# A change to a kernel

A Trainium2 kernel in raw Bass. Each change is traced through the code before it is run; then its result is given, and at the end why.

## The inputs

From the reference program:

~~~python
kernel_name = 'mk_pixart_seq_d4_seqx_r4_d05e4d'
~~~

The reference program's inputs, by name, type and shape:

~~~text
x: float32 [2, 1024, 256]
ctx_1024: float32 [2, 64, 256]
cond_1024: float32 [2, 256]
L0_xcond_Wq: float32 [256, 256]
L0_xcond_bq: float32 [256]
L0_xcond_Wkv: float32 [256, 512]
L0_xcond_bkv: float32 [512]
L0_xcond_Wp: float32 [256, 256]
L0_xcond_bp: float32 [256]
L0_xcond_Wss_q: float32 [256, 512]
L0_xcond_bss_q: float32 [512]
L0_xcond_Wss_kv: float32 [256, 512]
L0_xcond_bss_kv: float32 [512]
L1_xcond_ln_gamma: float32 [256]
L1_xcond_ln_beta: float32 [256]
L1_xcond_Wq: float32 [256, 256]
L1_xcond_Wk: float32 [256, 256]
L1_xcond_Wv: float32 [256, 256]
L1_xcond_router_W: float32 [768, 3]
L1_xcond_router_b: float32 [3]
L1_xcond_e_w1: float32 [3, 768, 512]
L1_xcond_e_b1: float32 [3, 512]
L1_xcond_e_w2: float32 [3, 512, 256]
L1_xcond_e_b2: float32 [3, 256]
L1_xcond_gate_w1: float32 [768, 256]
L1_xcond_gate_b1: float32 [256]
L1_xcond_gate_w2: float32 [256, 256]
L1_xcond_gate_b2: float32 [256]
L1_xcond_out_w: float32 [256, 256]
L1_xcond_out_b: float32 [256]
L2_xcond_W_mod: float32 [256, 1536]
L2_xcond_b_mod: float32 [1536]
L2_xcond_W_qkv: float32 [256, 768]
L2_xcond_b_qkv: float32 [768]
L2_xcond_W_proj: float32 [256, 256]
L2_xcond_b_proj: float32 [256]
L2_xcond_W_qc: float32 [256, 256]
L2_xcond_b_qc: float32 [256]
L2_xcond_W_kvc: float32 [256, 512]
L2_xcond_b_kvc: float32 [512]
L2_xcond_W_cproj: float32 [256, 256]
L2_xcond_b_cproj: float32 [256]
L2_xcond_W_mlp1: float32 [256, 1024]
L2_xcond_b_mlp1: float32 [1024]
L2_xcond_W_mlp2: float32 [1024, 256]
L2_xcond_b_mlp2: float32 [256]
L3_xcond_w_ada: float32 [256, 2304]
L3_xcond_b_ada: float32 [2304]
L3_xcond_w_qkv: float32 [256, 768]
L3_xcond_b_qkv: float32 [768]
L3_xcond_w_so: float32 [256, 256]
L3_xcond_b_so: float32 [256]
L3_xcond_w_q: float32 [256, 256]
L3_xcond_b_q: float32 [256]
L3_xcond_w_kv: float32 [256, 512]
L3_xcond_b_kv: float32 [512]
L3_xcond_w_co: float32 [256, 256]
L3_xcond_b_co: float32 [256]
L3_xcond_w_m1: float32 [256, 2048]
L3_xcond_b_m1: float32 [2048]
L3_xcond_w_m2: float32 [1024, 256]
L3_xcond_b_m2: float32 [256]
~~~

## The kernel

This version passes the check below. Parts that the changes do not touch are left out, as marked.

~~~python
from contextlib import ExitStack
import numpy as np
import concourse.bass as bass
import concourse.mybir as mybir
F32 = mybir.dt.float32
F32R = mybir.dt.float32r
ALU = mybir.AluOpType
ACT = mybir.ActivationFunctionType
X = mybir.AxisListType.X
P = 128
D = 256
KC = D // P
B = 2
L = 1024
T = L // P
NB = 2
TB = T // NB
BLK = TB * P
H = 16
HD = D // H
# ... lines 21 to 23 left out
E = 3
RH = 512
MC = E * RH // P
# ... lines 27 to 30 left out
QK_SCALE = float(HD) ** -0.5
# ... lines 32 to 44 left out
C_BQ2, C_BK2, C_BQC, C_BKC, C_BCP, C_BM1 = 76, 78, 80, 82, 84, 86
C_BQ3, C_BK3, C_BQ3C, C_BK3C, C_BM13 = 94, 96, 98, 100, 102
C_COND = 118
# ... lines 48 to 60 stand in the diff
        base = (nc.sbuf_base + 63) // 64 * 64
        top = [base]
        def at(name, shape, dt, offset):
            return nc.alloc_sbuf_tensor_at(name, shape, dt, offset=offset)
        def keep(name, shape, dt=F32):
            size = int(np.prod(shape[1:])) * 4
            o = top[0]
            top[0] = o + (size + 31) // 32 * 32
            return at(name, shape, dt, o)
        def region(size):
            o = top[0]
            top[0] += size
            return o
        def sem(name):
            return es.enter_context(nc.semaphore(name))
        ident = keep("ident", [P, P])
# ... lines 77 to 84 stand in the diff
        vb2 = keep("vb2", [P, D])
        vb3 = keep("vb3", [P, D])
        rb = keep("rb", [P, E])
        colT = keep("colT", [P, N_COL])
        mod2 = keep("mod2", [P, B, N_MC])
# ... lines 90 to 93 left out
        vw2 = keep("vw2", [P, B, N_VW])
        rc2 = keep("rc2", [P, B, E])
        mod = keep("mod", [P, N_MC])
        v_ctx = keep("v_ctx", [P, 3, HC, 32])
        kw = keep("kw", [P, KC, S + E])
# ... lines 99 to 105 stand in the diff
        mv = keep("mv", [P, NB, TB, 2])
# ... lines 107 to 114 stand in the diff
        rm = keep("rm", [P, NB, TB])
        RA = region(40 * 1024 + 64)
        RC1 = region(34 * 1024)
        RC2 = region(24 * 1024)
        RF = region(48 * 1024)
        assert top[0] <= nc.sbuf_usable_end, (top[0], nc.sbuf_usable_end)
        K1 = 1024
# ... lines 122 to 170 left out
        gT = at("gT", [P, NB, KC, BLK], F32, RC2 + 12 * K1)
        g1 = [at("g1_0", [P, KC, BLK], F32, RC2 + 20 * K1), at("g1_1", [P, KC, BLK], F32, RF + 44 * K1)]
        p1 = at("p1", [P, NB, TB, 2, S], F32, RF + 24 * K1)
        pT = at("pT", [E, NB, BLK], F32, RF + 28 * K1)
        p_bc = at("p_bc", [P, NB, E, BLK], F32, RF + 32 * K1)
        rT = [at("rT_0", [P, KC, BLK], F32, RF + 44 * K1), at("rT_1", [P, KC, BLK], F32, RC2 + 20 * K1)]
        qx = at("qx", [P, 4, L], F32R, RA)
        kx = at("kx", [P, 4, L], F32R, RA + 16 * K1)
        dense = [at(n, [P, L], F32R, o) for n, o in (("q_hi", RC2 + 8 * K1), ("q_lo", RA + 32 * K1),
                                                     ("k_hi", RC2), ("k_lo", RC2 + 4 * K1))]
        v2 = at("v2", [P, T, H * VS + HD], F32, RC2 + 12 * K1)
# ... lines 182 to 188 stand in the diff
        gelu = at("gelu", [P, 4, BLK], F32, RA + 32 * K1)
        gelus = [at("gelu_hi", [P, 4, BLK], F32R, RF + 16 * K1), at("gelu_lo", [P, 4, BLK], F32R, RF + 40 * K1)]
        gate3 = [at("gate3_0", [P, 4, BLK], F32, RA), at("gate3_1", [P, 4, BLK], F32, RF + 16 * K1)]
        up3 = [at("up3_0", [P, 4, BLK], F32, RA + 8 * K1), at("up3_1", [P, 4, BLK], F32, RF + 24 * K1)]
        taken = at("taken", [P, 2, H * S], F32, RA + 16 * K1)
# ... lines 194 to 196 left out
        ps = es.enter_context(nc.psum_tensor("ps", [P, 8, 512], F32))
        consts_ld, ident_ld, rows_ld, ctx_ld = sem("consts_ld"), sem("ident_ld"), sem("rows_ld"), sem("ctx_ld")
        s_mod_ld, s_kv_ld, s_l1_ld, rc1_ld = sem("s_mod_ld"), sem("s_kv_ld"), sem("s_l1_ld"), sem("rc1_ld")
        ra_ld, rc2_ld, out_stored = sem("ra_ld"), sem("rc2_ld"), [sem("out_stored0"), sem("out_stored1")]
        x_ld = [sem("x_ld0"), sem("x_ld1")]
        set_pe, set_act, set_dve, set_pool = sem("set_pe"), sem("set_act"), sem("set_dve"), sem("set_pool")
        mrow_done, mrow_copied = sem("mrow_done"), sem("mrow_copied")
        dve_step, ctx_var, ctx_rstd = sem("dve_step"), sem("ctx_var"), sem("ctx_rstd")
        begun = sem("begun")
        ve_ready, rstd_ready, xhat_ready = sem("ve_ready"), sem("rstd_ready"), sem("xhat_ready")
        ln_turned, hT_ready = sem("ln_turned"), sem("hT_ready")
        q_done, qT_ready = sem("q_done"), sem("qT_ready")
        kblk_ready, s_ready, s_read, p_exp, p_turned, pT_ready = (sem(n) for n in (
            "kblk_ready", "s_ready", "s_read", "p_exp", "p_turned", "pT_ready"))
        ts_ready, ts_read, top_marked, top_sub, top_exp, top_ready, tp_turned, tpT_ready, tpv_done, to_ready, to_turned, toT_ready = (sem(n) for n in (
            "ts_ready", "ts_read", "top_marked", "top_sub", "top_exp", "top_ready", "tp_turned", "tpT_ready", "tpv_done", "to_ready", "to_turned", "toT_ready"))
        pv_done, o_ready, o_turned, oT_ready = sem("pv_done"), sem("o_ready"), sem("o_turned"), sem("oT_ready")
        y_done, yT_ready, y_turned, x_final = sem("y_done"), sem("yT_ready"), sem("y_turned"), sem("x_final")
        p1s_done, p1_sub, p1_exp, p1_ready, p1_turned, p1T_hi, p1T_ready, vw_hi, vw_ready = (sem(n) for n in (
            "p1s_done", "p1_sub", "p1_exp", "p1_ready", "p1_turned", "p1T_hi", "p1T_ready", "vw_hi", "vw_ready"))
        lg_done, lg_sub, lg_exp, lg_ready, lg_turned, pT_made = (sem(n) for n in (
# ... lines 218 to 233 stand in the diff
        wk_ready, ws_ready, ws_read, wp_exp, wp_turned, wpT_ready, wpv_done, wo_ready = (sem(n) for n in (
            "wk_ready", "ws_ready", "ws_read", "wp_exp", "wp_turned", "wpT_ready", "wpv_done", "wo_ready"))
# ... lines 236 to 260 left out
        def _(sp):
            sp.dma_start(s_ctx[:, :], g["ctx_1024"].rearrange("b s d -> (b s) d")).then_inc(ctx_ld, 16)
            sp.dma_start(ident[:, :], g["c_ident"]).then_inc(ident_ld, 16)
# ... lines 264 to 269 left out
            for tile, name, part in ((s_gev, "L1_xcond_gate_w1", 1), (s_gan, "L1_xcond_gate_w1", 2),
                                     (s_rev, "L1_xcond_router_W", 1), (s_ran, "L1_xcond_router_W", 2)):
                sp.dma_start(tile[:, :, :], rows(g[name][part * D:(part + 1) * D, :])).then_inc(s_l1_ld, 16)
# ... lines 273 to 280 stand in the diff
                sp.dma_start(tile[:, :], g[name][a:z].unsqueeze(0).broadcast_to([P, z - a])).then_inc(consts_ld, 16)
            for i, name in enumerate(("L0_xcond_bkv", "L2_xcond_b_kvc", "L3_xcond_b_kv")):
                sp.dma_start(s_vb[:, i, :], g[name][D:2 * D].unsqueeze(0).broadcast_to([P, D])).then_inc(consts_ld, 16)
            sp.dma_start(b2[:, :], g["L1_xcond_e_b2"]).then_inc(consts_ld, 16)
# ... lines 285 to 293 left out
                sp.dma_start(kw[:, :, S:], rows(g["L1_xcond_router_W"][0:D, :])).then_inc(ra_ld, 16)
                sp.dma_start(w2[:, :, :], g["L1_xcond_e_w2"].rearrange("e (k p) n -> p (e k) n", p=P)).then_inc(ra_ld, 16)
            load_ra()
            def load_x0(b):
                sp.dma_start(x[:, 0:TB, :], g["x"][b, SHIFT:SHIFT + BLK, :].rearrange("(t p) d -> p t d", p=P)).then_inc(x_ld[0], 16)
            def sequence(b, more):
                xb = g["x"][b, :, :]
                sp.wait_ge(out_stored[1], b * 48 + 1)
# ... lines 302 to 308 stand in the diff
                sp.wait_ge(w32_done, b * NB * NC_HID + NC_HID)
                load_ra()
# ... lines 311 to 317 left out
                sp.dma_start(ob[SHIFT + BLK:L - SHIFT, :].rearrange("(t p) d -> p t d", p=P), x[:, TB:T - 1, :]).then_inc(out_stored[1], 16)
                sp.dma_start(ob[L - SHIFT:L, :], x[0:SHIFT, T - 1, :]).then_inc(out_stored[1], 16)
                sp.dma_start(ob[0:SHIFT, :], x[SHIFT:P, T - 1, :]).then_inc(out_stored[1], 16)
            sp.sem_inc(out_stored[1], 1)
# ... lines 322 to 329 left out
        def _(pe):
# ... lines 331 to 343 left out
            pe.transpose(ps[:, 0, 0:N_COL], s_rows[0:N_COL, :], ident[0:N_COL, 0:N_COL]).then_inc(set_pe, 1)
# ... lines 345 to 426 left out
            with pe.Fori(0, B) as b:
                def ln(i, k, bank=None):
                    pe.wait_ge(xhat_ready, b * 2 * N_LN + 2 * i + k + 1)
                    turn_block(k, xhat, bank).then_inc(ln_turned, 1)
# ... lines 431 to 529 left out
                def add_evidence(k):
# ... lines 531 to 533 left out
                    for t in range(TB):
                        rows, cols = slice(t * P, (t + 1) * P), slice(MC * P + D, MC * P + D + E)
# ... lines 536 to 551 left out
                for k in range(NB):
                    pe.wait_ge(lg_ready, b * NB + k + 1)
                    pe.sem_inc(passed, 1)
# ... lines 555 to 569 left out
                def routed_out(k):
# ... lines 571 to 573 left out
                    ins.then_inc(y_done, 1)
                for k in range(NB):
# ... lines 576 to 578 left out
                    for m in range(MC + 2):
                        n = k * MC + m
                        if m < MC:
# ... lines 582 to 586 left out
                            through_evidence(bank, m, k).then_inc(h1_done, 1)
                        if m >= 2:
# ... lines 589 to 592 left out
                            ins.then_inc(w2_done, 1)
# ... lines 594 to 609 left out
                pe.wait_ge(v_ready, b * NB + 1)
                linear(2, wqk2, KC, hT[:, 0])
# ... lines 612 to 666 stand in the diff
                        for half in range(2):
                            o = 32 * (2 * e + half)
                            ins = pe.matmul(ps[o:o + 32, 7, :], v2[:, kc, VS * (2 * p + e):VS * (2 * p + e) + 32],
# ... lines 670 to 693 stand in the diff
                        if m == NB:
                            pe.wait_ge(v_ready, b * NB + NB)
                        ins = queries_keys(1, qk, 4 + 2 * qk, (k,))
                        if m == 2 * NB - 1:
# ... lines 698 to 727 stand in the diff
                    residual(2, k, False, wproj, (hT_ready, b * (2 * N_LN + 2) + 6 + k + 1), hT)
                for k in range(NB):
# ... lines 730 to 945 left out
        def _(act):
            def affine(dst, src, scale, bias):
                return act.activation(dst, src, ACT.Identity, bias=bias, scale=scale)
# ... lines 949 to 990 left out
            with act.Fori(0, B) as b:
                act.wait_ge(begun, b + 1)
                def ln(i, k, cols, bank=None):
                    bank = 4 * k if bank is None else bank
                    act.wait_ge(ln_turned, b * 2 * N_LN + 2 * i + k + 1)
                    for c in range(KC):
                        if cols is None:
                            ins = act.activation(hT[:, k, c, :], ps[:, bank + c, :], ACT.Copy)
                        else:
                            table, scale, bias = cols
                            ins = affine(hT[:, k, c, :], ps[:, bank + c, :], table[:, scale + c:scale + c + 1], table[:, bias + c:bias + c + 1])
                        if i == 4:
                            ins = affine(hs[:, k, 0, c, :], ps[:, bank + c, :], table[:, scale + c:scale + c + 1], table[:, bias + c:bias + c + 1])
                    ins.then_inc(hT_ready, 1)
# ... lines 1005 to 1014 left out
                def context_attention(i, norm, norm_cols, col, done, scale, bias, next_ln, cols):
# ... lines 1016 to 1033 left out
                    for t in range(T + 2):
# ... lines 1035 to 1040 left out
                        if t == T - 2:
                            act.wait_ge(y_done, b * 12 + done + 1)
                            residual(0, 0, scale, bias)
                    act.wait_ge(y_done, b * 12 + done + 2)
# ... lines 1045 to 1047 left out
                def evidence_exp(k):
                    act.wait_ge(p1_sub, b * NB + k + 1)
                    act.activation(p1[:, k, :, 0, :], p1[:, k, :, 0, :], ACT.Exp, scale=L1_SCALE).then_inc(p1_exp, 1)
                def evidence_turned(k):
                    act.wait_ge(p1_turned, b * NB + k + 1)
                    act.activation(p1T[:, k, :], ps[:, 4 * k, :], ACT.Copy).then_inc(p1T_hi, 1)
# ... lines 1054 to 1058 left out
                for k in range(NB):
                    act.wait_ge(lg_sub, b * NB + k + 1)
                    act.activation(lg[:, k, :, :], lg[:, k, :, :], ACT.Exp).then_inc(lg_exp, 1)
# ... lines 1062 to 1066 left out
                for k in range(NB):
                    act.wait_ge(lg_turned, b * NB + k + 1)
                    act.activation(pT[:, k, :], ps[0:E, 4 * k + 3, :], ACT.Copy).then_inc(pT_made, 1)
# ... lines 1070 to 1080 left out
                def routed(k):
                    act.wait_ge(w2_done, n0 + k * MC + MC)
# ... lines 1083 to 1085 left out
                for n in range(NB * MC):
                    act.wait_ge(h1_done, n0 + n + 1)
                    if n >= 4:
                        act.wait_ge(w2_done, n0 + n - 3)
                    m = n % MC
                    act.activation(ring[:, n % 4, :], ps[:, n % 4, :], ACT.Silu, bias=mod[:, M_HB + m:M_HB + m + 1]).then_inc(h1_act, 1)
                    if n == MC + 1:
                        routed(0)
                    if n == MC + 10:
                        ln(2, 0, (mod, M_SC_A, M_SH_A), 4)
# ... lines 1096 to 1124 stand in the diff
                        act.wait_ge(ring_ready, u0 + turned[p - 2])
# ... lines 1126 to 1159 stand in the diff
                    for c in range(KC):
                        ins = act.activation(hT[:, k, c, :], ps[:, 4 * k + c, :], ACT.Copy)
                    ins.then_inc(hT_ready, 1)
                for k in range(NB):
                    act.wait_ge(y_done, b * 12 + 4 + k + 1)
# ... lines 1165 to 1195 left out
                def window_exp(u):
                    act.wait_ge(ws_read, u0 + u + 1)
                    act.activation(prob[:, u % 2, :], prob[:, u % 2, :], ACT.Exp, scale=QK_SCALE).then_inc(wp_exp, 1)
                def window_copy(u):
# ... lines 1200 to 1202 left out
                    act.activation(wprobT[:, u % 2, :, :], ps[:, 4:6, :].rearrange("p a (j q) -> p (a j) q", q=P), ACT.Copy).then_inc(wpT_ready, 1)
# ... lines 1204 to 1212 left out
                for k in range(NB):
                    act.wait_ge(y_done, b * 12 + 8 + k + 1)
                    residual(k, 6 * k, M3_G_SA, mod[:, M_BG + 4:M_BG + 4 + KC])
                t0 = b * T
                def top_copy(t):
# ... lines 1218 to 1220 left out
                    act.activation(prob3[:, t % 3, :], ps[:, 0:2, :].rearrange("p a n -> p (a n)"), ACT.Copy).then_inc(ts_read, 1)
# ... lines 1222 to 1224 left out
                def turned(t):
# ... lines 1226 to 1295 left out
        def _(dve):
            steps = [0]
            def link(ins):
                steps[0] += 1
                ins.then_inc(dve_step, 1)
                dve.wait_ge(dve_step, steps[0])
# ... lines 1302 to 1304 left out
            dve.tensor_scalar(s_st[:, 8:9], s_st[:, 7:8], EPS5, None, ALU.add)
            dve.tensor_scalar(s_st[:, 9:10], s_st[:, 7:8], EPS6, None, ALU.add).then_inc(ctx_var, 1)
            dve.wait_ge(ctx_rstd, 1)
            for v in range(2):
                dve.tensor_scalar(s_xh[:, v, :], s_ctx[:, :], s_st[:, 6:7], s_st[:, 10 + v:11 + v], ALU.subtract, ALU.mult)
# ... lines 1310 to 1317 stand in the diff
            def plus_biases(first, bank, lot, lots, chunks):
                n = lots * chunks
# ... lines 1320 to 1370 left out
            with dve.Fori(0, B) as b:
                dve.sem_clear(dve_step)
                steps[0] = 0
                def statistics(i, k):
# ... lines 1375 to 1380 left out
                    dve.tensor_scalar(ve[:, k, :], mv[:, k, :, 1], EPS5 if i < 2 else EPS6, None, ALU.add).then_inc(ve_ready, 1)
# ... lines 1382 to 1469 left out
                def evidence_lo(k):
                    dve.wait_ge(p1T_hi, b * NB + k + 1)
                    dve.tensor_tensor(p1lo[:, k, :], ps[0:S, 4 * k, :], p1T[0:S, k, :].bitcast(F32), ALU.subtract).then_inc(p1T_ready, 1)
# ... lines 1473 to 1479 left out
                for k in range(NB):
# ... lines 1481 to 1485 left out
                    dve.tensor_tensor(lg[:, k, :, :], lg[:, k, :, :], rm[:, k, :].unsqueeze(2).broadcast_to([P, TB, E]), ALU.subtract).then_inc(lg_sub, 1)
# ... lines 1487 to 1493 left out
                def gated(k):
                    dve.wait_ge(y_done, b * 12 + 2 + k + 1)
# ... lines 1496 to 1505 left out
                for n in range(NB * MC):
                    dve.wait_ge(h1_act, n0 + n + 1)
                    dve.tensor_tensor(ring[:, n % 4, :], ring[:, n % 4, :], p_bc[:, n // MC, n % MC // 4, :], ALU.mult).then_inc(h1_ready, 1)
# ... lines 1509 to 1523 left out
                uses = [0]
                def place():
                    n = uses[0]
                    uses[0] += 1
                    dve.wait_ge(ring_ready, u0 + n + 1)
                    return ps[:, 2 * (n % 2):2 * (n % 2) + 2, :].rearrange("p a q -> p (a q)")
                def low_parts(qk):
                    dve.wait_ge(hi_ready, b * 2 * KC + qk + 1)
# ... lines 1532 to 1549 stand in the diff
                    for half in range(2):
                        ins = dve.tensor_tensor(xhat[:, half * TB:(half + 1) * TB, 2 * HD * p:2 * HD * (p + 1)].rearrange("p t (e d) -> p t e d", d=HD),
# ... lines 1552 to 1581 stand in the diff
                n0 = b * NB * NC_HID
                def tokens_lo(k):
                    dve.wait_ge(hT_ready, b * (2 * N_LN + 2) + 10 + k + 1)
                    dve.tensor_tensor(hs[:, k, 1, :, :], hT[:, k, :, :], hs[:, k, 0, :, :].bitcast(F32), ALU.subtract).then_inc(hs_lo, 1)
                def hidden_lo(n):
                    dve.wait_ge(h2_ready, n0 + n + 1)
                    dve.tensor_tensor(gelus[1][:, n % 4, :], gelu[:, n % 4, :], gelus[0][:, n % 4, :].bitcast(F32), ALU.subtract).then_inc(h2_lo, 1)
# ... lines 1589 to 1617 left out
                def window_centre(u):
# ... lines 1619 to 1623 left out
                    dve.tensor_tensor(prob[:, u % 2, :].rearrange("p (h s) -> p h s", s=P), sc,
                                      mx[:, u % 2, 0:HC].unsqueeze(2).broadcast_to([P, HC, P]), ALU.subtract).then_inc(ws_read, 1)
# ... lines 1626 to 1687 left out
                def add(k, bank):
# ... lines 1689 to 1745 left out
        def _(pool):
# ... lines 1747 to 1752 left out
            with pool.Fori(0, B) as b:
                def ln(i, blocks=range(NB)):
                    for k in blocks:
                        pool.wait_ge(ve_ready, b * 2 * N_LN + 2 * i + k + 1)
                        pool.tensor_tensor(rstd[:, k, :], ve[:, k, :], minus_half[:, :], ALU.pow).then_inc(rstd_ready, 1)
                ln(0)
                pool.tensor_copy(vw[:, :], vw2[:, b, :]).then_inc(vw_hi, 1)
                pool.wait_ge(vw_hi, b + 1)
# ... lines 1761 to 1777 stand in the diff
                pool.wait_ge(rc1_ld, 9 * 16)
                for i, (parts, w) in enumerate(((w1s, wm1), (w2s, wm2))):
                    pool.tensor_copy(parts[:, 0, :, :], w[:, :, :]).then_inc(w_hi, 1)
                    pool.wait_ge(w_hi, b * 2 + i + 1)
                    pool.tensor_tensor(parts[:, 1, :, :], w[:, :, :], parts[:, 0, :, :].bitcast(F32), ALU.subtract).then_inc(w_split, 1)
# ... lines 1783 to 1785 left out
                pool.sem_inc(passed, 1)
                pairs = v3[:, :, :, :].rearrange("p t (j o) d -> p (t j) o d", o=2)
                pool.memset(pairs[:, :, 0, HD:2 * HD], 0.0)
                pool.memset(pairs[:, :, 1, 0:HD], 0.0).then_inc(v3_clear, 1)
# ... lines 1790 to 1801 left out
                def centre(t):
                    pool.wait_ge(top_marked, t0 + t + 1)
                    sc = prob3[:, t % 3, :].rearrange("p (h s) -> p h s", s=S)
                    pool.tensor_tensor(sc, sc, m8[:, t % 2, :, 0].unsqueeze(2).broadcast_to([P, H, S]), ALU.subtract).then_inc(top_sub, 1)
# ... lines 1806 to 1811 left out
def constants():
    row = np.arange(P)
    head_mask = (row[:, None] // HD == np.arange(HC)).astype(np.float32)
    ones_ctx = (row[:, None] // S == np.arange(64 - 2 * HD)).astype(np.float32)
# ... lines 1816 to 1835 stand in the diff
    arrays = {n: np.ascontiguousarray(np.asarray(a)) for n, a in inputs.items()}
    arrays.update(constants())
# ... lines 1838 to 1845 left out
~~~

## The check

Each version is built for the chip and then run in the instruction-level simulator with its race detector on. The run must end, and the outputs must be finite and agree with the reference within bounds. A version can fail by a data race, a semaphore race, a deadlock, NaN or inf, wrong values, a read of memory that it has not written, or a refusal by the build. The simulator fills memory that was never written with NaN and refuses most reads of bytes that still belong to an earlier tile.

## Change 1, to the kernel above

~~~diff
--- before.py
+++ after.py
@@ -48,13 +48,16 @@
 N_COL = 122
 N_LN, N_Q, N_RES, N_CA = 8, 3, 8, 3
 NP = H // 2
-N_SCORE = 2 + H * T + NP + NP
-N_SPREAD = 2 * NP
-N_RING = N_SCORE + N_SPREAD
+N_RING = 2 + H * T + NP
+N_KEY = 4 * T * NP + NP
+KA = 3 * HD + 2
+N_SPR = 12 * 16
 UNITS = H * T
 LEAD = 20
 N_RA = 12 * 16
 N_UNIT = T * KC
+def key_entries(p):
+    return 2 * max(0, 2 * T * (p + 1) + 2 - LEAD) + p + 1
 def build(nc, out, g):
     es = ExitStack()
     with es:
@@ -77,8 +80,6 @@
         head_mask = keep("head_mask", [P, HC])
         ones_ctx = keep("ones_ctx", [P, 32])
         ones_win = keep("ones_win", [P, 2, 32])
-        sel = keep("sel", [P, 4, 4, P], F32R)
-        k_aug = keep("k_aug", [P, 1])
         minus_half = keep("minus_half", [P, TB])
         sel3 = keep("sel3", [E, E, P])
         b2 = keep("b2", [E, D])
@@ -99,7 +100,6 @@
         kT = keep("kT", [P, 3, KC, S])
         rc = keep("rc", [P, E])
         x = keep("x", [P, T, D])
-        s_sel = at("s_sel", [P, 4, 4, P], F32, top[0])
         hT = keep("hT", [P, NB, KC, BLK])
         s_st = at("s_st", [P, 16], F32, top[0])
         st = keep("st", [P, NB, TB, 6])
@@ -107,8 +107,9 @@
         ve = keep("ve", [P, NB, TB])
         rstd = keep("rstd", [P, NB, TB])
         mx = keep("mx", [P, 2, H])
-        mm = keep("mm", [P, 2, T])
-        mh = keep("mh", [P, 2, T], F32R)
+        mm = keep("mm", [P, 2, 2, T])
+        mhl = keep("mhl", [P, 2, 2, 2, T], F32R)
+        mxT = keep("mxT", [4 * T, 2, P], F32R)
         fr = keep("fr", [P, 2, TB, 4])
         r1m = keep("r1m", [P, NB, TB])
         lg = keep("lg", [P, NB, TB, E])
@@ -182,7 +183,6 @@
         pt = at("pt", [P, 8, L], F32, RF + 16 * K1)
         full = [hT[:, qk].rearrange("p c q -> p (c q)") for qk in range(2)]
         accS = at("accS", [P, 2, BLK], F32, RF + 8 * K1)
-        mt = at("mt", [P, T, P], F32, RF + 12 * K1)
         w1s = at("w1s", [P, 2, KC, HID], F32R, RA)
         w2s = at("w2s", [P, 2, NC_HID, D], F32R, RA + 16 * K1)
         hs = at("hs", [P, NB, 2, KC, BLK], F32R, RF + 24 * K1)
@@ -218,16 +218,17 @@
             "lg_done", "lg_sub", "lg_exp", "lg_ready", "lg_turned", "pT_made"))
         g1_done, g1_ready, g2_done, gT_ready, pbc_done, pbc_ready = (sem(n) for n in (
             "g1_done", "g1_ready", "g2_done", "gT_ready", "pbc_done", "pbc_ready"))
-        mt_clear, ot_turned, passed = sem("mt_clear"), sem("ot_turned"), sem("passed")
+        ot_turned, passed = sem("ot_turned"), sem("passed")
+        fill_ld, spread_ld, mrow_ld = sem("fill_ld"), [sem(f"spread_ld{i}") for i in range(4)], [sem("mrow_ld0"), sem("mrow_ld1")]
         h1_done, h1_act, h1_ready, w2_done, rT_ready = (sem(n) for n in (
             "h1_done", "h1_act", "h1_ready", "w2_done", "rT_ready"))
         h2_done, h2_ready, w22_done = sem("h2_done"), sem("h2_ready"), sem("w22_done")
         h3_done, h3_read, h3_ready, w32_done = sem("h3_done"), sem("h3_read"), sem("h3_ready"), sem("w32_done")
         v_done, v_ready, v2_clear = sem("v_done"), sem("v_ready"), sem("v2_clear")
-        ring_ready, ring_read, spread_read, hi_ready, lo_ready, full_done, full_ready = (sem(n) for n in (
-            "ring_ready", "ring_read", "spread_read", "hi_ready", "lo_ready", "full_done", "full_ready"))
-        st_ready, pt_ready, pv2_done, acc_read, mt_ready = (sem(n) for n in (
-            "st_ready", "pt_ready", "pv2_done", "acc_read", "mt_ready"))
+        ring_ready, ring_read, hi_ready, lo_ready, full_done, full_ready = (sem(n) for n in (
+            "ring_ready", "ring_read", "hi_ready", "lo_ready", "full_done", "full_ready"))
+        st_ready, st_read, pv2_done, acc_read, mt_ready = (sem(n) for n in (
+            "st_ready", "st_read", "pv2_done", "acc_read", "mt_ready"))
         w_hi, w_split, hs_lo, h2_lo = sem("w_hi"), sem("w_split"), sem("hs_lo"), sem("h2_lo")
         qk3_done, qk3_ready, v3_done, v3_ready, v3_clear = (sem(n) for n in (
             "qk3_done", "qk3_ready", "v3_done", "v3_ready", "v3_clear"))
@@ -273,8 +274,6 @@
             sp.dma_start(head_mask[:, :], g["c_head_mask"]).then_inc(consts_ld, 16)
             sp.dma_start(ones_ctx[:, :], g["c_ones_ctx"]).then_inc(consts_ld, 16)
             sp.dma_start(ones_win[:, :, :], g["c_ones_win"]).then_inc(consts_ld, 16)
-            sp.dma_start(s_sel[:, :, :, :], g["c_sel"]).then_inc(consts_ld, 16)
-            sp.dma_start(k_aug[:, :], g["c_k_aug"]).then_inc(consts_ld, 16)
             sp.dma_start(sel3[:, :, :], g["c_sel3"]).then_inc(consts_ld, 16)
             for tile, name, a, z in ((vb2, "L2_xcond_b_qkv", 2 * D, 3 * D), (vb3, "L3_xcond_b_qkv", 2 * D, 3 * D),
                                      (rb, "L1_xcond_router_b", 0, E)):
@@ -302,7 +301,7 @@
                 sp.dma_start(x[:, TB:T - 1, :], xb[SHIFT + BLK:L - SHIFT, :].rearrange("(t p) d -> p t d", p=P)).then_inc(x_ld[1], 16)
                 sp.dma_start(x[0:SHIFT, T - 1, :], xb[L - SHIFT:L, :]).then_inc(x_ld[1], 16)
                 sp.dma_start(x[SHIFT:P, T - 1, :], xb[0:SHIFT, :]).then_inc(x_ld[1], 16)
-                sp.wait_ge(ring_read, b * N_SCORE + N_SCORE)
+                sp.wait_ge(ring_read, b * N_RING + N_RING)
                 sp.wait_ge(pv2_done, b * T * NP + T * NP)
                 sp.dma_start(w3a[:, :, :], rows(g["L3_xcond_w_m1"])).then_inc(rc2_ld, 16)
                 sp.dma_start(w3b[:, :, :], rows(g["L3_xcond_w_m2"])).then_inc(rc2_ld, 16)
@@ -612,55 +611,46 @@
                 residual(1, 1, True)
                 ln(2, 1)
                 values(1)
-                uses, read_by = [0, 0], [None, None]
-                def take(sem, n):
-                    place = uses[0] % 2
+                uses, keys = [0], [0]
+                entry_of = {}
+                def take():
+                    n = uses[0]
                     uses[0] += 1
-                    if read_by[place]:
-                        pe.wait_ge(*read_by[place])
-                    read_by[place] = sem, n
-                    return 2 * place
-                def take_dve():
-                    uses[1] += 1
-                    return take(ring_read, b * N_SCORE + uses[1])
-                def take_act():
-                    return take(spread_read, b * N_SPREAD + uses[0] - uses[1] + 1)
+                    if n >= 2:
+                        pe.wait_ge(ring_read, b * N_RING + n - 1)
+                    return 2 * (n % 2)
+                def take_key():
+                    n = keys[0]
+                    keys[0] += 1
+                    if n >= 3:
+                        pe.wait_ge(st_read, b * N_KEY + n - 2)
+                    return 4 + n % 3
                 def queries_keys(c, qk, bank, blocks=range(NB)):
                     for k in blocks:
                         ins = linear(bank + k, wqk2, qk * KC + c, hT[:, k])
                     return ins
-                def spread(p, qk):
-                    bank = take_act()
-                    for half in range(2):
-                        for part in range(2):
-                            ins = pe.matmul(ps[:, bank + half, :], sel[:, p % 4, 2 * qk + part, :],
-                                            dense[2 * qk + part][:, half * 512:(half + 1) * 512], start=part == 0, stop=part == 1)
-                    ins.then_inc(ring_ready, 1)
                 def query_scores(p, u):
                     e, t = 1 - u % 2, u // 2
-                    r = slice(64 * e, 64 * e + 64)
-                    bank = take_dve()
+                    r = slice(64 * e, 64 * e + 3 * HD)
+                    bank = take()
                     for half in range(2):
                         ins = pe.matmul(ps[:, bank + half, :], qx[r, p % 4, t * P:(t + 1) * P], kx[r, p % 4, half * 512:(half + 1) * 512],
                                         start=True, stop=True)
                     ins.then_inc(ring_ready, 1)
                 def turn_maxima(p):
-                    bank = take_dve()
+                    bank = take_key()
                     pe.wait_ge(mt_ready, b * NP + p + 1)
-                    for t in range(T):
-                        ins = pe.transpose(ps[:, bank + t // TB, t % TB * P:(t % TB + 1) * P], mt[:, t, :], ident[:, :])
-                    ins.then_inc(ring_ready, 1)
+                    pe.transpose(ps[0:4 * T, bank, 0:P], mhl[:, p % 2, :, :, :].rearrange("p e i t -> p (e i t)").bitcast(F32), ident[:, :]).then_inc(st_ready, 1)
                 def key_scores(p, u, half):
                     kc, e = u // 2, u % 2
-                    r = slice(64 * e, 64 * e + 64)
-                    n = 2 * (2 * T * p + u) + half
-                    if n >= 3:
-                        pe.wait_ge(pt_ready, b * 4 * T * NP + n - 2)
-                    pe.matmul(ps[:, 4 + n % 3, :], kx[r, p % 4, kc * P:(kc + 1) * P], qx[r, p % 4, half * 512:(half + 1) * 512],
+                    r = slice(64 * e, 64 * e + KA)
+                    bank = take_key()
+                    entry_of[2 * T * p + u] = keys[0]
+                    pe.matmul(ps[:, bank, :], kx[r, p % 4, kc * P:(kc + 1) * P], qx[r, p % 4, half * 512:(half + 1) * 512],
                               start=True, stop=True).then_inc(st_ready, 1)
                 def weigh_values(w):
                     p, kc = w // T, w % T
-                    pe.wait_ge(pt_ready, b * 4 * T * NP + 4 * w + 4)
+                    pe.wait_ge(st_read, b * N_KEY + entry_of[2 * w + 1])
                     if kc == 0 and p >= 1:
                         pe.wait_ge(acc_read, b * NP + p)
                     for e in range(2):
@@ -670,24 +660,19 @@
                                             pt[:, (2 * kc + e) % 8, half * 512:(half + 1) * 512], start=kc == 0, stop=kc == T - 1)
                     ins.then_inc(pv2_done, 1)
                 def finish(p):
-                    bank = take_dve()
+                    bank = take()
                     pe.wait_ge(acc_read, b * NP + p + 1)
                     for j in range(TB):
                         ins = pe.transpose(ps[:, bank, j * P:(j + 1) * P], accS[:, p % 2, j * P:(j + 1) * P], ident[:, :])
                     ins.then_inc(ring_ready, 1)
                 for qk in range(2):
-                    queries_keys(0, qk, take_dve(), (1,)).then_inc(ring_ready, 1)
-                pe.wait_ge(ring_read, b * N_SCORE + 2)
-                for qk in range(2):
-                    spread(0, qk)
-                with_maximum = []
+                    queries_keys(0, qk, take(), (1,)).then_inc(ring_ready, 1)
                 for n in range(-LEAD, UNITS):
                     (p, u), m = divmod(n, 2 * T), n + LEAD
+                    q, at_m = divmod(m, 2 * T)
                     if n >= 0:
-                        if n == 0:
-                            pe.wait_ge(full_ready, b + 1)
                         if u == 0:
-                            pe.wait_ge(ring_read, b * N_SCORE + with_maximum[p])
+                            pe.wait_ge(mrow_ld[p % 2], b * 4 * 16 * NP // 2 + 4 * 16 * (p // 2 + 1))
                         key_scores(p, u, 0)
                     if m < 2 * NB:
                         qk, k = divmod(m, NB)
@@ -698,30 +683,27 @@
                             ins.then_inc(full_done, 1)
                             pe.wait_ge(v2_clear, b + 1)
                     if m < UNITS:
-                        if m % (2 * T) == 0:
-                            pe.wait_ge(spread_read, b * N_SPREAD + 2 * (m // (2 * T)) + 2)
-                        query_scores(m // (2 * T), m % (2 * T))
+                        if at_m == 0:
+                            if q == 0:
+                                pe.wait_ge(fill_ld, b * 32 + 32)
+                            pe.wait_ge(spread_ld[q % 4], b * 2 * N_SPR + N_SPR * (q // 4 + 1))
+                        query_scores(q, at_m)
                     if n >= 0:
                         key_scores(p, u, 1)
-                    if n >= 5 and n % 4 == 1:
-                        weigh_values((n - 5) // 2)
-                        weigh_values((n - 3) // 2)
-                    q, at_m = divmod(m, 2 * T)
-                    if at_m == 2 and 1 <= q <= NP:
+                    if n >= 4 and n % 2 == 0:
+                        weigh_values((n - 4) // 2)
+                    if at_m == 1 and 1 <= q <= NP:
+                        if q == 1:
+                            pe.wait_ge(full_ready, b + 1)
                         turn_maxima(q - 1)
-                        with_maximum.append(uses[1])
-                    if at_m in (8, 12) and q + 1 < NP:
-                        if q + 1 == NP // 2 and at_m == 8:
-                            pe.wait_ge(lo_ready, b * 2 + 2)
-                        spread(q + 1, (at_m - 8) // 4)
                     if u == 13 and p >= 1:
                         finish(p - 1)
                 weigh_values(T * NP - 2)
                 weigh_values(T * NP - 1)
                 finish(NP - 1)
-                assert uses == [N_RING, N_SCORE]
+                assert uses == [N_RING] and keys == [N_KEY]
                 for k in range(NB):
-                    pe.wait_ge(ring_read, b * N_SCORE + N_SCORE)
+                    pe.wait_ge(ring_read, b * N_RING + N_RING)
                     turn_block(k, xhat).then_inc(ot_turned, 1)
                 pe.wait_ge(rc1_ld, 9 * 16)
                 for k in range(NB):
@@ -1096,29 +1078,28 @@
                 routed(1)
                 ln(2, 1, (mod, M_SC_A, M_SH_A))
                 u0 = b * N_RING
-                uses = [0]
-                def place():
-                    n = uses[0]
-                    uses[0] += 1
-                    act.wait_ge(ring_ready, u0 + n + 1)
-                    return ps[:, 2 * (n % 2):2 * (n % 2) + 2, :].rearrange("p a q -> p (a q)")
+                keys, turned = [0], {}
                 def high_parts(c, qk):
                     if c == 0:
-                        affine(dense[2 * qk][:, :], place(), 1.0, colT[:, C_BQ2 + (C_BK2 - C_BQ2) * qk:C_BQ2 + (C_BK2 - C_BQ2) * qk + 1]).then_inc(hi_ready, 1)
+                        act.wait_ge(ring_ready, u0 + qk + 1)
+                        affine(dense[2 * qk][:, :], ps[:, 2 * qk:2 * qk + 2, :].rearrange("p a q -> p (a q)"), 1.0,
+                               colT[:, C_BQ2 + (C_BK2 - C_BQ2) * qk:C_BQ2 + (C_BK2 - C_BQ2) * qk + 1]).then_inc(hi_ready, 1)
                     else:
                         act.activation(dense[2 * qk][:, :], full[qk], ACT.Copy).then_inc(hi_ready, 1)
-                def spread(p, qk):
-                    if qk == 0:
-                        act.activation(qx[:, p % 4, :], place(), ACT.Copy).then_inc(spread_read, 1)
-                    else:
-                        affine(kx[:, p % 4, :], place(), 1.0, k_aug[:, 0:1]).then_inc(spread_read, 1)
+                def next_key():
+                    n = keys[0]
+                    keys[0] += 1
+                    act.wait_ge(st_ready, b * N_KEY + n + 1)
+                    return 4 + n % 3
+                def maximum_rows(p):
+                    act.activation(mxT[:, p % 2, :], ps[0:4 * T, next_key(), 0:P], ACT.Copy).then_inc(st_read, 1)
                 def probabilities(p, u):
                     for half in range(2):
-                        n = 2 * (2 * T * p + u) + half
-                        act.wait_ge(st_ready, b * 4 * T * NP + n + 1)
-                        if u % 2 == 0 and half == 0 and n >= 16:
-                            act.wait_ge(pv2_done, b * T * NP + n // 4 - 3)
-                        act.activation(pt[:, u % 8, half * 512:(half + 1) * 512], ps[:, 4 + n % 3, :], ACT.Exp, scale=QK_SCALE).then_inc(pt_ready, 1)
+                        n = 2 * T * p + u
+                        bank = next_key()
+                        if u % 2 == 0 and half == 0 and n >= 8:
+                            act.wait_ge(pv2_done, b * T * NP + n // 2 - 3)
+                        act.activation(pt[:, u % 8, half * 512:(half + 1) * 512], ps[:, bank, :], ACT.Exp, scale=QK_SCALE).then_inc(st_read, 1)
                 def outputs(p):
                     act.wait_ge(pv2_done, b * T * NP + T * p + T)
                     if p >= 2:
@@ -1126,34 +1107,31 @@
                     act.activation(accS[:, p % 2, :], ps[:, 7, :], ACT.Copy).then_inc(acc_read, 1)
                 for qk in range(2):
                     high_parts(0, qk)
-                for qk in range(2):
-                    spread(0, qk)
                 act.wait_ge(full_done, b + 1)
                 for qk in range(2):
                     col = (C_BQ2, C_BK2)[qk] + 1
                     ins = affine(full[qk], ps[:, 4 + 2 * qk:6 + 2 * qk, :].rearrange("p a q -> p (a q)"), 1.0, colT[:, col:col + 1])
                 ins.then_inc(full_ready, 1)
-                turned = []
+                act.wait_ge(full_ready, b + 1)
+                for i in range(4):
+                    act.wait_ge(spread_ld[i], b * 2 * N_SPR + N_SPR)
+                for qk in range(2):
+                    high_parts(1, qk)
+                scored = 2
                 for n in range(-LEAD, UNITS):
                     (p, u), m = divmod(n, 2 * T), n + LEAD
+                    q, at_m = divmod(m, 2 * T)
+                    if m < UNITS:
+                        scored += 1
                     if n >= 0:
                         probabilities(p, u)
-                    if m < UNITS:
-                        uses[0] += 1
-                    if u == 2 and p >= 1:
+                    if at_m == 1 and 1 <= q <= NP:
+                        maximum_rows(q - 1)
+                    if u == 4 and p >= 1:
                         outputs(p - 1)
-                    q, at_m = divmod(m, 2 * T)
-                    if at_m == 2 and 1 <= q <= NP:
-                        uses[0] += 1
-                    if at_m in (8, 12) and q + 1 < NP:
-                        spread(q + 1, (at_m - 8) // 4)
-                    if q + 1 == NP // 2 - 1 and at_m in (11, 13):
-                        if at_m == 11:
-                            act.wait_ge(full_ready, b + 1)
-                        high_parts(1, (at_m - 11) // 2)
                     if u == 13 and p >= 1:
-                        uses[0] += 1
-                        turned.append(uses[0])
+                        scored += 1
+                        turned[p - 1] = scored
                 outputs(NP - 1)
                 for k in range(NB):
                     act.wait_ge(ot_turned, b * NB + k + 1)
@@ -1310,8 +1288,7 @@
             dve.tensor_copy(s_xh[:, 2, :], s_ctx[:, :]).then_inc(set_dve, 1)
             dve.wait_ge(set_pe, 1)
             dve.tensor_copy(colT[:, :], ps[:, 0, 0:N_COL]).then_inc(set_dve, 1)
-            dve.wait_ge(consts_ld, 13 * 16)
-            dve.tensor_copy(sel[:, :, :, :], s_sel[:, :, :, :])
+            dve.wait_ge(consts_ld, 11 * 16)
             link(dve.memset(v_ctx2[:, :, :, :, :], 0.0))
             dve.wait_ge(set_dve, 2)
             dve.wait_ge(set_pe, 3)
@@ -1532,18 +1509,13 @@
                     col = (C_BQ2, C_BK2)[qk]
                     dve.scalar_tensor_tensor(dense[2 * qk + 1][:, :], place(), colT[:, col:col + 1], dense[2 * qk][:, :].bitcast(F32),
                                              ALU.add, ALU.subtract).then_inc(ring_read, 1)
-                def query_maximum(u):
+                def query_maximum(p, u):
                     e, t = 1 - u % 2, u // 2
-                    return dve.tensor_reduce(mm[:, e, t:t + 1], place(), X, ALU.max).then_inc(ring_read, 1)
+                    return dve.tensor_reduce(mm[:, p % 2, e, t:t + 1], place(), X, ALU.max).then_inc(ring_read, 1)
                 def maxima(p):
-                    dve.wait_ge(ring_read, b * N_SCORE + reads())
-                    link(dve.tensor_copy(mh[:, :, :], mm[:, :, :]))
-                    cols = mt[:, :, :].rearrange("p t (e c) -> p e t c", e=2)
-                    dve.tensor_copy(cols[:, :, :, 48], mh[:, :, :].bitcast(F32))
-                    dve.tensor_tensor(cols[:, :, :, 49], mm[:, :, :], mh[:, :, :].bitcast(F32), ALU.subtract).then_inc(mt_ready, 1)
-                    dve.wait_ge(mt_ready, b * NP + p + 1)
-                def add_maxima(p):
-                    dve.tensor_tensor(qx[:, p % 4, :], place(), qx[:, p % 4, :].bitcast(F32), ALU.add).then_inc(ring_read, 1)
+                    dve.wait_ge(ring_read, u0 + uses[0])
+                    link(dve.tensor_copy(mhl[:, p % 2, :, 0, :], mm[:, p % 2, :, :]))
+                    dve.tensor_tensor(mhl[:, p % 2, :, 1, :], mm[:, p % 2, :, :], mhl[:, p % 2, :, 0, :].bitcast(F32), ALU.subtract).then_inc(mt_ready, 1)
                 def finish(p):
                     acc = place()[:, 0:BLK].rearrange("p (j e h c) -> p j e h c", j=TB, e=2, h=2)
                     link(dve.reciprocal(fr[:, p % 2, :, :].rearrange("p j (e h) -> p j e h", h=2), acc[:, :, :, :, HD]))
@@ -1552,30 +1524,19 @@
                                                 acc[:, :, :, half, 0:HD],
                                                 fr[:, p % 2, :, :].rearrange("p j (e h) -> p j e h", h=2)[:, :, :, half].unsqueeze(3).broadcast_to([P, TB, 2, HD]), ALU.mult)
                     ins.then_inc(ring_read, 1)
-                spreads = [0]
-                def reads():
-                    return uses[0] - spreads[0]
                 for qk in range(2):
                     low_parts(qk)
-                uses[0] += 2
-                spreads[0] += 2
-                dve.wait_ge(mt_clear, b + 1)
                 for n in range(-LEAD, UNITS):
                     (p, u), m = divmod(n, 2 * T), n + LEAD
                     q, at_m = divmod(m, 2 * T)
                     if m < UNITS:
-                        query_maximum(at_m)
-                    if at_m == 2 and 1 <= q <= NP:
-                        add_maxima(q - 1)
-                    if at_m in (8, 12) and q + 1 < NP:
-                        uses[0] += 1
-                        spreads[0] += 1
+                        query_maximum(q, at_m)
+                        if at_m == 2 * T - 1:
+                            maxima(q)
                     if u == 13 and p >= 1:
                         finish(p - 1)
-                    if m < UNITS and at_m == 2 * T - 1:
-                        maxima(q)
                 finish(NP - 1)
-                assert uses[0] == N_RING and reads() == N_SCORE
+                assert uses[0] == N_RING
                 build_keys(1)
                 residual_norm(2)
                 context_attention(1, 3)
@@ -1761,17 +1722,47 @@
                 pool.tensor_tensor(vw[S:2 * S, :], vw2[S:2 * S, b, :], vw[S:2 * S, :].bitcast(F32), ALU.subtract).then_inc(vw_ready, 1)
                 pool.wait_ge(vw_ready, b + 1)
                 ln(1)
-                pool.wait_ge(y_done, b * 12 + 2)
+                ln(2)
+                def spread(p):
+                    if p == 0:
+                        pool.wait_ge(ring_read, b * N_RING + 2)
+                    if p == NP // 2:
+                        pool.wait_ge(lo_ready, b * 2 + 2)
+                    if p >= 4:
+                        pool.wait_ge(st_ready, b * N_KEY + 4 * T * (p - 3) + p - 2)
+                    if p == 0 or p >= 4:
+                        pool.sem_inc(passed, 1)
+                    for qk, wide in enumerate((qx, kx)):
+                        for e in range(2):
+                            r = 32 * (p % 4) + HD * e
+                            for i, part in enumerate(((0, 1, 0), (0, 0, 1))[qk]):
+                                pool.dma_start(wide[64 * e + HD * i:64 * e + HD * (i + 1), p % 4, :], dense[2 * qk + part][r:r + HD, :]).then_inc(spread_ld[p % 4], 16)
+                def maximum_rows(p):
+                    pool.wait_ge(st_read, b * N_KEY + key_entries(p))
+                    pool.sem_inc(passed, 1)
+                    for e in range(2):
+                        for i in range(2):
+                            r = 64 * e + 3 * HD + i
+                            o = (2 * e + i) * T
+                            pool.dma_start(qx[r:r + 1, p % 4, :].rearrange("r (t c) -> r t c", c=P), mxT[o:o + T, p % 2, :]).then_inc(mrow_ld[p % 2], 16)
+                pool.wait_ge(h1_done, b * NB * MC + NB * MC)
+                pool.wait_ge(w2_done, b * NB * MC + NB * MC)
                 pool.sem_inc(passed, 1)
-                pool.memset(mt[:, :, :], 0.0).then_inc(mt_clear, 1)
-                ln(2)
+                for e in range(2):
+                    pool.dma_start(kx[64 * e + 3 * HD:64 * e + KA, :, :], g["c_fill"]).then_inc(fill_ld, 16)
                 pool.wait_ge(y_turned, b * 2 * N_RES + 4)
                 pool.sem_inc(passed, 1)
                 pool.memset(v2[:, :, H * VS:], 0.0)
                 pool.memset(v2[:, :, 0:H * VS].rearrange("p t (h d) -> p t h d", d=VS)[:, :, :, HD:VS], 1.0).then_inc(v2_clear, 1)
+                for p in range(4):
+                    spread(p)
                 for qk in range(2):
                     pool.wait_ge(hi_ready, b * 2 * KC + 2 + qk + 1)
                     pool.tensor_tensor(dense[2 * qk + 1][:, :], full[qk], dense[2 * qk][:, :].bitcast(F32), ALU.subtract).then_inc(lo_ready, 1)
+                for p in range(NP):
+                    maximum_rows(p)
+                    if p >= 1 and p + 3 < NP:
+                        spread(p + 3)
                 ln(3)
                 pool.wait_ge(pv2_done, b * T * NP + T * NP)
                 pool.sem_inc(passed, 1)
@@ -1816,20 +1807,11 @@
     ones_win = np.zeros((P, 2, 2 * HD), np.float32)
     ones_win[:, 0, :HD] = 1
     ones_win[:, 1, HD:] = 1
-    sel = np.zeros((P, 4, 4, P), np.float32)
-    d = np.arange(HD)
-    for pp in range(4):
-        for e in range(2):
-            r = 32 * pp + HD * e + d
-            for part, places in enumerate(((0, 2), (1,), (0, 1), (2,))):
-                for place in places:
-                    sel[r, pp, part, 64 * e + HD * place + d] = 1
-    k_aug = np.zeros((P, 1), np.float32)
-    k_aug[[48, 49, 64 + 48, 64 + 49]] = -1
+    fill = np.full((2, 4, L), -1, np.float32)
     sel3 = np.zeros((E, E, P), np.float32)
     sel3[np.arange(E), np.arange(E)] = 1
     return {"c_ident": np.eye(P, dtype=np.float32), "c_head_mask": head_mask, "c_ones_ctx": ones_ctx,
-            "c_ones_win": ones_win, "c_sel": sel, "c_k_aug": k_aug, "c_sel3": sel3}
+            "c_ones_win": ones_win, "c_fill": fill, "c_sel3": sel3}
 def kernel(**inputs):
     import concourse.bacc as bacc
     from concourse.bass_utils import run_bass_kernel_spmd
~~~

### Trace

1. Hunks in order.
- Constants: `N_RING` = 2+128+8 = 138, `N_KEY` = 264, `KA` = 50, `N_SPR` = 192, `key_entries`.
- SBUF: `sel`, `k_aug`, `s_sel`, `mt` removed; `mm` doubled; `mhl` [128,2,2,2,8] and `mxT` [32,2,128] added, both F32R.
- Semaphores: `fill_ld`, four `spread_ld`, two `mrow_ld`, `st_read` added; `mt_clear`, `spread_read`, `pt_ready` removed.
- SP: two constant loads removed; the `ring_read` wait uses `N_RING`.
- PE: ring on banks 0-3, key ring on banks 4-6; `turn_maxima` transposes `mhl`; `spread` removed.
- ACT: `maximum_rows` writes `mxT`; `high_parts(1, ·)` moves before the loop; `outputs` moves to u = 4.
- DVE: `consts_ld` wait becomes 11·16; `maxima` writes `mhl`; `add_maxima` removed.
- Pool: DMAs into `qx` and `kx` (`spread`, `maximum_rows`, fill); `mt` memset removed.
- Host: `c_fill` = −1 replaces `c_sel` and `c_k_aug`.

2. Counts. `consts_ld` loses two DMAs, 13 → 11, which agrees. Ring takes: 2 + 128 queries + 8 `finish` = 138. Key takes: 256 + 8 `turn_maxima` (m = 16q+1, q = 1..8, up to 129 ≤ 147) = 264. Both asserts hold. Space shrinks, since `sel` alone frees 8 KiB.

3. `key_entries(p)`. `turn_maxima(p)` falls at m = 16(p+1)+1, so n = m−20, after both halves of unit n. That gives 2(n+1) keys plus p+1 turns. For p = 0 it is max(0, −2)·2+1 = 1. For p = 1, n = 13 and it is 28+2 = 30; the formula gives 2·14+2 = 30. ACT walks the same order, `probabilities` then `maximum_rows`, so Pool's `st_read` wait names the right copy.

4. Is pair p−4 finished before `spread(p)` overwrites its slot? For p = 4 the wait is `st_ready >= 32 + 2 = 34`. Pair 0 has 32 keys, with turn 0 (entry 1) and turn 1 (entry 30) among them, so the last key of pair 0 is entry 34. For p = 7 the wait is 128+5 = 133: 128 keys and turns 0..4, turn 4 at n = 61. The query reads of pair p−4 are earlier matmuls, and the Trainium skill, "TensorE: Matmul & The Clock Gate", states that matmuls complete in program order. The overwrite is ordered. The same wait, met in `spread(4)`, precedes `maximum_rows(4)` writing rows 48-49 of slot 0.

5. Deadlock? Pool runs max(0), max(1), spread(4), max(2), spread(5), and so on. spread(4) needs entry 34 (n = 15). PE needs `spread_ld[0] >= 384` at m = 64, n = 44. It needs `mrow_ld[0] >= 128` at n = 32; max(2) needs the turn at n = 29, which PE issues earlier. spread(5) needs n = 31, spread(7) needs n = 63 and is used at n = 92. `lo_ready >= 2` comes before the Pool loop. ACT waits for the four first spreads, and Pool's spread(0) needs `ring_read >= 2`, which needs only `high_parts(0, ·)`. No cycle forms.

6. DMA semaphore generations. `spread_ld[0]` reaches 192; PE (m = 0) and ACT wait for 192. The next increments follow `st_ready >= 34`, incremented by PE after its wait, with ACT's reads before it through `take_key`. `mrow_ld[0]`: PE waits for 64 at n = 0; max(2) follows `st_read` of the n = 29 entry, which is after that wait. Per sequence the totals are 384 and 256, matching `b * 2 * N_SPR` and `b * 4 * 16 * NP // 2`. `fill_ld` gains 32 per sequence and is waited at m = 0. Each wait sits on a full batch.

7. Reuse of `mxT`. ACT writes `mxT[:, p % 2, :]` at n = 16p−3. The earlier reader is the four DMAs of `maximum_rows(p-2)`. PE waits on `mrow_ld` for pair p−2 at n = 16(p−2), then increments `st_ready` for later entries, and ACT's `next_key` waits on those. For p = 2 the wait is at n = 0 and the write at n = 29. Ordered through PE.

8. Reuse of `mhl` and `mm`. DVE `maxima(p+2)` waits on `ring_read`, after `place()` waited on `ring_ready` from query matmuls at m ≥ 16(p+2), which PE issues after the transpose at m = 16p+17. `mm[:, p % 2]` is rewritten after `maxima(p)` read it. The `dve.wait_ge(mt_ready, ...)` is gone, but PE waits on `mt_ready` in `turn_maxima(p)` before the queries of pair p+2. Closed by that chain.

9. `dense`. Spreads 0-3 read `dense` after `ring_read >= 2`, which follows `hi_ready`. ACT overwrites the hi parts after all four `spread_ld` waits. Pool overwrites the lo parts after `hi_ready >= 3`, which follows those waits. Spreads 4-7 follow `lo_ready`. Rows: q is hi, lo, hi and k is hi, hi, lo, as `sel` placed them. Rows 48-49 hold max hi and lo against −1. `mhl` flattened (e i t) gives row (2e+i)·8, matching `o`.

10. Banks 4-7. The `full` matmuls write banks 4-7 at m = 0..3, and ACT reads them before `full_ready`. The first `take_key` has no wait at n = 0, but `pe.wait_ge(full_ready, b + 1)` stands just before it at q = 1. Bank 7: `weigh_values` with kc = 0 for pair 1 is at n = 20 (w = 8) and waits `acc_read >= 1`. ACT's `outputs(0)` is at n = 20, after `probabilities`; it needs `pv2_done >= 8`, from w = 7 at n = 18, and key halves of n = 20, which PE issues before weighing. The slot `pt[:, 0]` at n = 8 waits `pv2_done >= 1` from n = 4. `turned[p-2]` is set at u = 13 of pair p−1, before `outputs(p)`. All hold.

11. RA aliasing. `kx` fill at RA+16K follows `h1_done` and `w2_done` totals, and spreads into `qx` follow `y_turned >= 4`. The placement of the earlier RA tiles is left out.

12. Legality. The fill casts F32 `c_fill` into F32R `kx`. The Trainium skill, "DMA: Bandwidth & Descriptors", states that a float32r destination always casts and that casting is for GpSimd only; all these DMAs are on Pool. The same page warns against SBUF patterns whose later dims step partitions. The `qx[r:r + 1]` view [1,8,128] steps only inside its partition, and `mxT[o:o + T]` [8,128] takes partitions from dim 0. The element counts agree at 1024, though the shapes differ in rank. The matmuls contract over 48 and 50 rows starting at partition 0 or 64, reading only rows written by spread, fill and max DMAs. The transpose writes 32 partitions × 128 fp32, and ACT copies from partition 0. Whether the builder accepts unequal-rank DMA shapes, the Trainium skill does not say.

13. Removed waits. `pool.wait_ge(y_done, b * 12 + 2)` guarded only `mt`. `pe.wait_ge(ring_read, ... + 2)` guarded the PE spread; `take` at n = 2 and 3 still waits for `ring_read` 1 and 2, and DVE's read follows ACT's through `hi_ready`, so banks 0-3 stay guarded.

14. Weighing. No certain fault appears in counts, ordering or initialisation. The riskiest new access is the Pool `spread(p)` overwrite of `qx` and `kx` slots, closed by `pool.wait_ge(st_ready, b * N_KEY + 4 * T * (p - 3) + p - 2)`. The residual risks are a build refusal of the row DMA and the RA aliasing in omitted lines. The forecast is a pass.

Verdict before the run: it passes the check (chance of passing: 62 in 100).

### Result

The version passed the check. It also gave the right result on a Trainium2 chip.

## Why change 1 passed

A near version read memory that it had not written, or went out of bounds:

~~~text
RuntimeError: Attempt to read data for sbuf tensor qx_160 (id: 117) accessed memory that's potentially conflicting with
  - qx_rows_162 (line 66, 
~~~

From that version to this one (the hunks that bear on the fault; 4 others are left out):

~~~diff
--- before.py
+++ after.py
@@ -177,5 +178,4 @@
         qx = at("qx", [P, 4, L], F32R, RA)
         kx = at("kx", [P, 4, L], F32R, RA + 16 * K1)
-        rows_of = [at("qx_rows", [P, 4, L], F32, RA), at("kx_rows", [P, 4, L], F32, RA + 16 * K1)]
         dense = [at(n, [P, L], F32R, o) for n, o in (("q_hi", RC2 + 8 * K1), ("q_lo", RA + 32 * K1),
                                                      ("k_hi", RC2), ("k_lo", RC2 + 4 * K1))]
@@ -296,35 +296,4 @@
             def load_x0(b):
                 sp.dma_start(x[:, 0:TB, :], g["x"][b, SHIFT:SHIFT + BLK, :].rearrange("(t p) d -> p t d", p=P)).then_inc(x_ld[0], 16)
-            def spread(b, p):
-                if p == 0:
-                    sp.wait_ge(ring_read, b * N_RING + 2)
-                if p == NP // 2:
-                    sp.wait_ge(lo_ready, b * 2 + 2)
-                if p >= 4:
-                    sp.wait_ge(st_ready, b * N_KEY + 4 * T * (p - 3) + p - 2)
-                for qk, wide in enumerate(rows_of):
-                    for e in range(2):
-                        r = 32 * (p % 4) + HD * e
-                        for i, part in enumerate(((0, 1, 0), (0, 0, 1))[qk]):
-                            sp.dma_start(wide[64 * e + HD * i:64 * e + HD * (i + 1), p % 4, :], dense[2 * qk + part][r:r + HD, :].bitcast(F32)).then_inc(spread_ld[p % 4], 16)
-            def maximum_rows(b, p):
-                sp.wait_ge(st_read, b * N_KEY + key_entries(p))
-                for e in range(2):
-                    for i in range(2):
-                        r = 64 * e + 3 * HD + i
-                        o = (2 * e + i) * T
-                        sp.dma_start(rows_of[0][r:r + 1, p % 4, :].rearrange("r (t c) -> r t c", c=P), mxT[o:o + T, p % 2, :].bitcast(F32)).then_inc(mrow_ld[p % 2], 16)
-            def self_attention_rows(b):
-                sp.wait_ge(h1_done, b * NB * MC + NB * MC)
-                sp.wait_ge(w2_done, b * NB * MC + NB * MC)
-                for e in range(2):
-                    for i, wide in enumerate(rows_of):
-                        sp.dma_start(wide[64 * e + 3 * HD:64 * e + 64, :, :], g["c_fill"][i]).then_inc(fill_ld, 16)
-                for p in range(4):
-                    spread(b, p)
-                for p in range(NP):
-                    maximum_rows(b, p)
-                    if p >= 1 and p + 3 < NP:
-                        spread(b, p + 3)
             def sequence(b, more):
                 xb = g["x"][b, :, :]
@@ -676,5 +644,5 @@
                 def key_scores(p, u, half):
                     kc, e = u // 2, u % 2
-                    r = slice(64 * e, 64 * e + 64)
+                    r = slice(64 * e, 64 * e + KA)
                     bank = take_key()
                     entry_of[2 * T * p + u] = keys[0]
@@ -1756,11 +1724,44 @@
                 ln(1)
                 ln(2)
+                def spread(p):
+                    if p == 0:
+                        pool.wait_ge(ring_read, b * N_RING + 2)
+                    if p == NP // 2:
+                        pool.wait_ge(lo_ready, b * 2 + 2)
+                    if p >= 4:
+                        pool.wait_ge(st_ready, b * N_KEY + 4 * T * (p - 3) + p - 2)
+                    if p == 0 or p >= 4:
+                        pool.sem_inc(passed, 1)
+                    for qk, wide in enumerate((qx, kx)):
+                        for e in range(2):
+                            r = 32 * (p % 4) + HD * e
+                            for i, part in enumerate(((0, 1, 0), (0, 0, 1))[qk]):
+                                pool.dma_start(wide[64 * e + HD * i:64 * e + HD * (i + 1), p % 4, :], dense[2 * qk + part][r:r + HD, :]).then_inc(spread_ld[p % 4], 16)
+                def maximum_rows(p):
+                    pool.wait_ge(st_read, b * N_KEY + key_entries(p))
+                    pool.sem_inc(passed, 1)
+                    for e in range(2):
+                        for i in range(2):
+                            r = 64 * e + 3 * HD + i
+                            o = (2 * e + i) * T
+                            pool.dma_start(qx[r:r + 1, p % 4, :].rearrange("r (t c) -> r t c", c=P), mxT[o:o + T, p % 2, :]).then_inc(mrow_ld[p % 2], 16)
+                pool.wait_ge(h1_done, b * NB * MC + NB * MC)
+                pool.wait_ge(w2_done, b * NB * MC + NB * MC)
+                pool.sem_inc(passed, 1)
+                for e in range(2):
+                    pool.dma_start(kx[64 * e + 3 * HD:64 * e + KA, :, :], g["c_fill"]).then_inc(fill_ld, 16)
                 pool.wait_ge(y_turned, b * 2 * N_RES + 4)
                 pool.sem_inc(passed, 1)
                 pool.memset(v2[:, :, H * VS:], 0.0)
                 pool.memset(v2[:, :, 0:H * VS].rearrange("p t (h d) -> p t h d", d=VS)[:, :, :, HD:VS], 1.0).then_inc(v2_clear, 1)
+                for p in range(4):
+                    spread(p)
                 for qk in range(2):
                     pool.wait_ge(hi_ready, b * 2 * KC + 2 + qk + 1)
                     pool.tensor_tensor(dense[2 * qk + 1][:, :], full[qk], dense[2 * qk][:, :].bitcast(F32), ALU.subtract).then_inc(lo_ready, 1)
+                for p in range(NP):
+                    maximum_rows(p)
+                    if p >= 1 and p + 3 < NP:
+                        spread(p + 3)
                 ln(3)
                 pool.wait_ge(pv2_done, b * T * NP + T * NP)
~~~

The exposed place is the matmul reads of `qx` and `kx`, whose rows now arrive by DMA. The check refuses most reads of bytes that belong to another tile, these matmul reads among them, so here the writer and the reader must use the same name.

The line that holds this is `for qk, wide in enumerate((qx, kx))` in Pool's `spread`. `maximum_rows` likewise writes `qx[r:r + 1, p % 4, :]`, and the fill writes `kx`.

Those tiles are F32R. The Trainium skill, "DMA: Bandwidth & Descriptors", states that a float32r destination always casts and that only GpSimd casts, hence `pool.dma_start`.

The near version issued these DMAs from SP into `rows_of`, the F32 tiles `qx_rows` and `kx_rows` at `RA` and `RA + 16 * K1`, while PE read `qx`. Its message names that pair: `qx_160` conflicting with `qx_rows_162`. The reading instruction is not named; it is likely the first `query_scores` matmul. The deciding rule comes from the message and the check. That version on a chip: not run.

In the version that passed, no printed DMA writes rows 50 to 63 of each 64-row half; the near version's fill wrote rows 48 to 63 of both tiles, and its `key_scores` read all 64. `key_scores` stops at `64 * e + KA`, 50 rows: 48 spread rows, then two maximum rows in `qx` and two fill rows in `kx`. `query_scores` reads 48.

The trace in hindsight. Step 12 came nearest to the deciding point: the casting DMAs sit on Pool, and the matmuls read only rows written by spread, fill and maximum DMAs. It did not state that writer and reader share the names `qx` and `kx`, which is what the near version broke; step 14 ranked the slot overwrite as riskiest instead. The recount confirms 138, 264, 30, 34 and 133. The result settles both open doubts: the build accepted the [1,8,128] from [8,128] row DMA, and the earlier `RA` tiles caused no conflict. Step 11 rested on left-out lines for their placement.

To carry over. When DMAs start filling a float32r matmul operand, check that they write under the tile name the matmul reads, rather than through an F32 tile at the same offset. Check also that the matmul's row slice ends where the written rows end.
